# A change to a kernel

A Trainium2 kernel in raw Bass. Each change is traced through the code before it is run; then its result is given, and at the end why.

## The inputs

From the reference program:

~~~python
kernel_name = 'mk_seq_preln_d1_jaxref_r4_9e9750'
~~~

The reference program's inputs, by name, type and shape:

~~~text
L0_attn_X: float32 [2, 2048, 256]
L0_attn_Wq: float32 [256, 256]
L0_attn_Wv: float32 [256, 256]
L0_attn_q_norm_w: float32 [16, 16]
L0_attn_v_norm_w: float32 [16, 16]
L0_ffn_Wg: float32 [256, 32]
L0_ffn_W1: float32 [32, 256, 128]
L0_ffn_W2: float32 [32, 128, 256]
L0_ffn_W3: float32 [32, 256, 128]
L0_ffn_Ws1: float32 [256, 256]
L0_ffn_Ws2: float32 [256, 256]
L0_ffn_Ws3: float32 [256, 256]
~~~

## The kernel

This version passes the check below. Parts that the changes do not touch are left out, as marked.

~~~python
from contextlib import ExitStack
import concourse.bass as bass
from concourse import mybir
F32 = mybir.dt.float32
F16 = mybir.dt.float16
I32 = mybir.dt.int32
U32 = mybir.dt.uint32
ALU = mybir.AluOpType
ACT = mybir.ActivationFunctionType
AX_X = mybir.AxisListType.X
P = 128
LN_EPS = 1e-5
# ... lines 13 to 19 left out
        self.r3 = t % 3
        self.r4 = t % 4
        self.r8 = t % 8
        self.p = t // 2
        self.pb = self.p % 2
def pipelined(n, depth, step):
    for i in range(n + depth):
        def tile_of(skew, more=0):
            return Tile(i - skew) if 0 <= i - skew < n + more else None
# ... lines 29 to 31 left out
def wait(eng, sem, count, most=None):
    if count > 0:
        eng.wait_ge(sem, count if most is None else min(count, most))
def build(nc, X, Wq, Wv, q_norm_w, v_norm_w, Wg, W1, W2, W3, Ws1, Ws2, Ws3, out):
    B, L, D = X.shape
    H, d = q_norm_w.shape
# ... lines 38 to 41 left out
    NT = T // P
    NTB = L // P
    KC = D // P
    FC = FS // P
# ... lines 46 to 51 stand in the diff
    PADS_FROM = 8
    PADS_BY = PADS_FROM + 48
    NE = 3 * (E + 1)
    STR = T + P
    RW = D + E + E
    DST = D + E
    ROWS = T * TOP_K
    NR = 2 * H + 2
    EARLY = 5
    AHEAD1 = 5
    LAG = 3
    HG = P // d
    NP_ = H // 2
    PB = 24
    ZC = 32
# ... lines 67 to 76 stand in the diff
        return P + 2 * (j - NU) + h if mixed(j) else j
    def mixed_among(n):
# ... lines 79 to 89 left out
    ctx = ExitStack()
    with ctx:
        def sb(name, shape, dt=F32):
            return ctx.enter_context(nc.sbuf_tensor(name, shape, dt))
        def pb(name):
            return ctx.enter_context(nc.psum_tensor(name, [P, 512], F32))
        def sem(name):
            return ctx.enter_context(nc.semaphore(name))
# ... lines 98 to 102 left out
        xall = sb("xall", [P, NT, D])
# ... lines 104 to 108 left out
        ident = sb("ident", [P, P])
        tri = sb("tri", [P, P])
        wqc = sb("wqc", [P, KC])
        wvc = sb("wvc", [P, KC])
# ... lines 113 to 116 left out
        head_mask = sb("head_mask", [P, KC, P])
# ... lines 118 to 132 left out
        mv2, mv1 = mv[:, 0:8], mv[:, 8:8 + NT]
# ... lines 134 to 141 left out
        st2 = sb("st2", [P, 6])
        nb = sb("nb", [P, 2, 2])
        ss = sb("ss", [P, 4, NR])
        rr = sb("rr", [P, 2, NR])
# ... lines 146 to 149 left out
        w_bd = sb("w_bd", [P, 2, KC * P])
# ... lines 151 to 165 left out
        cut = [0]
        def part(width):
# ... lines 168 to 180 stand in the diff
        wq_in = s_sb.rearrange("p j g r l -> p (j g r l)")[:, 0:512].rearrange("p (k c) -> p k c", k=2)
        wv_in = s_sb.rearrange("p j g r l -> p (j g r l)")[:, 512:1024].rearrange("p (k c) -> p k c", k=2)
# ... lines 183 to 186 left out
        xr = xg
# ... lines 188 to 195 left out
        def w13_staged(j):
# ... lines 197 to 233 left out
        blk = sb("blk", [P, 2])
        ejc = sb("ejc", [P, 2])
# ... lines 236 to 256 stand in the diff
        y_out = [sem(f"y_out{b}") for b in range(8)]
        parts_in = [sem(f"parts_in{b}") for b in range(PB)]
# ... lines 259 to 261 left out
        QT = TG // P
        HEAD_CONSTS = 13
# ... lines 264 to 270 stand in the diff
        def _(sp):
            sp.dma_start(xall[:, 0:4, :], x_tiles[:, 0:4, :]).then_inc(S["x_first"], 16)
            sp.dma_start(wq_in, Wq.rearrange("(k p) c -> p k c", p=P)).then_inc(S["w_in"], 16)
            sp.dma_start(wv_in, Wv.rearrange("(k p) c -> p k c", p=P)).then_inc(S["w_in"], 16)
            sp.dma_start(xall[:, 4:8, :], x_tiles[:, 4:8, :]).then_inc(S["x_second"], 16)
            for wc, w in ((wqc, q_norm_w), (wvc, v_norm_w)):
# ... lines 277 to 300 left out
            def store_pad(e):
                sp.reg_load(pad_at[e % 4], pad_i[0:1, e:e + 1])
                at = nc.s_assert_within(sp.snap(pad_at[e % 4]), 0, E * STR, skip_runtime_bounds_check_because="a place of the table")
# ... lines 304 to 307 left out
            for j in range(NJ):
# ... lines 309 to 312 left out
                if mixed(j):
                    for h in range(2):
                        r = block_at[(2 * j + h) % 4]
                        sp.reg_load(r, brow[0:1, column(j, h):column(j, h) + 1])
                        at = nc.s_assert_within(sp.snap(r), 0, E * STR, skip_runtime_bounds_check_because="a half block of the table")
                        sp.dma_start(xg[h * HB:(h + 1) * HB, j % 8, :], xs[bass.ds(at, HB)]).then_inc(loaded[j % 8], 16)
                else:
                    r = block_at[j % 4]
                    sp.reg_load(r, brow[0:1, column(j):column(j) + 1])
                    at = nc.s_assert_within(sp.snap(r), 0, E * STR, skip_runtime_bounds_check_because="a block of the table")
# ... lines 323 to 343 left out
        def _(pool):
            def pool_wait(sem, count):
                wait(pool, sem, count)
            pool.memset(ident[:], 0.0).then_inc(S["ident_done"], 1)
            pool.wait_ge(S["ident_done"], 1)
            pool.affine_select(out=ident[:], in_=ident[:], compare_op=ALU.not_equal, fill=1.0, base=0,
                               pattern=[[-1, P]], channel_multiplier=1).then_inc(S["ident_done"], 1)
            c = [0]
            def chain(ins):
                c[0] += 1
                ins.then_inc(S["consts_pool"], 1)
                pool.wait_ge(S["consts_pool"], c[0])
# ... lines 356 to 368 left out
            chain(pool.affine_select(out=tri[:], in_=tri[:], compare_op=ALU.is_ge, fill=0.0, base=0,
                                     pattern=[[1, P]], channel_multiplier=-1))
            chain(pool.memset(head_mask[:], 1.0))
            for base, mult in ((0, 1), (d - 1, -1)):
                for g in range(KC):
                    v = head_mask[:, g, :].rearrange("p (h e) -> p h e", e=d)
                    chain(pool.affine_select(out=v, in_=v, compare_op=ALU.is_ge, fill=0.0, base=base,
                                             pattern=[[-d * mult, HG], [0, d]], channel_multiplier=mult))
# ... lines 377 to 382 left out
            chain(pool.affine_select(out=tri16[:], in_=tri16[:], compare_op=ALU.is_ge, fill=0.0, base=-1,
                                     pattern=[[1, P]], channel_multiplier=-1))
# ... lines 385 to 388 left out
            def scatter(a, k):
                pool.indirect_dma_start(out=xs, out_offset=bass.IndirectOffsetOnAxis(ap=posi[:, a.r8, k:k + 1], axis=0),
                                        in_=xr[:, a.r8, :], in_offset=None).then_inc(scattered[a.r8], 16)
            def step(tile_of):
                if (a := tile_of(9)) is not None:
                    pool_wait(S["xr_done"], a.t + 1)
                    pool_wait(S["prob_done"], a.p + 1)
                    pool_wait(S["dest_done"], a.t + 1)
                    pool_wait(S["pos_done"], a.p + 1)
# ... lines 398 to 408 stand in the diff
                    scatter(a, 3)
            pipelined(NT, 9, step)
            pool.wait_ge(S["ys_zeroed"], 16 * ZC)
            for j in range(NJ):
                pool.wait_ge(S["y_done"], j + 1)
                wait(pool, S["y2_done"], mixed_among(j + 1))
# ... lines 415 to 421 left out
        def _(act):
            act.preload_act_table_set("natural_log_exp_and_others")
            def normalise(t):
                if t < EARLY:
                    wait(act, S["nb1_done"], (t + 2) // 3 + 1)
                    bias, scale = nb1[:, t:t + 1], rs1[:, t:t + 1]
# ... lines 428 to 447 stand in the diff
                if (a := tile_of(6)) is not None:
                    wait(act, S["x2T_ps"], a.t + 1)
                    wait(act, S["xnT_ps"], a.t + 6, NT)
                    act.copy(x2T_all[:, :, a.t * P:(a.t + 1) * P], pT0[:, 0:D].rearrange("p (g m) -> p g m", g=KC)
                             ).then_inc(S["x2T_done"], 1)
                    if a.t == NT - 2:
                        act.wait_ge(S["ot_ps"], NT)
                        act.dma_start(w2[:], W2.rearrange("e p c -> p e c")).then_inc(S["w2_in"], 16)
                if (a := closing(tile_of(8))) is not None:
                    wait(act, S["nmx_done"], a.p + 1)
# ... lines 458 to 486 stand in the diff
                    wait(act, S["vm_done"], a.p)
                    act.copy(rk[:].rearrange("p h e -> p (h e)"), pT0[:, D:D + 2 * E]).then_inc(S["rk_done"], 1)
                if (a := closing(tile_of(7))) is not None:
# ... lines 490 to 492 left out
                    act.copy(lg[:, a.pb].rearrange("p h e -> p (h e)"), pT0[:, P:P + 2 * E]).then_inc(S["lg_done"], 1)
                if (a := closing(tile_of(6))) is not None:
# ... lines 495 to 502 stand in the diff
                    first = 0 if a.t < NT else 2 * H
                    wait(act, S["ss_done"], a.t + 1, NT)
                    wait(act, S["var2_done"], a.t + 1 - LAG)
                    act.activation(lnm[:, first:NR], ss[:, a.r4, first:NR], ACT.Ln, bias=eps_col[:]).then_inc(S["ln_done"], 1)
                if (a := closing(tile_of(7))) is not None:
                    wait(act, S["max_done"], 2 * a.p + 2)
                    act.activation(nmx[:, a.pb, :], m8[:, :, 0], ACT.Copy, scale=-1.0).then_inc(S["nmx_done"], 1)
                if (a := tile_of(1, LAG)) is not None:
                    first = 0 if a.t < NT else 2 * H
                    wait(act, S["ln_done"], a.t + 1)
                    wait(act, S["rms_done"], a.t)
                    act.activation(guess[:, first:NR], lnm[:, first:NR], ACT.Exp, scale=-0.5).then_inc(S["guess_done"], 1)
                if (a := closing(tile_of(7))) is not None:
                    wait(act, S["nmx_done"], a.p + 1)
# ... lines 517 to 530 stand in the diff
                wait(act, S["h_ps"], FC * g + m + 1)
# ... lines 532 to 621 left out
        def _(pe):
# ... lines 623 to 630 left out
            for k in range(KC):
                for n, w in enumerate((wq_in, wv_in)):
                    for o in range(KC):
                        at = n * D + o * P
# ... lines 635 to 637 left out
            def shared_half(g, m, n):
                for k in range(KC):
                    last = pe.matmul(h_bank(g, m, n)[:], ws13[:, k, n, m * P:(m + 1) * P],
                                     x2T_all[:, k, g * TG:(g + 1) * TG], start=(k == 0), stop=(k == KC - 1))
                if n == 1:
                    last.then_inc(S["h_ps"], 1)
            def shared_h(g, m):
                pe.wait_ge(S["gsh_done"], FC * (g - 1) + m + 1)
                shared_half(g, m, 0)
                shared_half(g, m, 1)
            def shared_z(g):
                pe.wait_ge(S["gsh_done"], FC * (g + 1))
                for q in range(QT):
                    wait(pe, S["z_done"], min(QT * g + q - 1, QT * LATE))
                    wait(pe, S["summed"], QT * (g - LATE) + q - 1)
                    for m in range(FC):
# ... lines 654 to 744 stand in the diff
                if (a := closing(tile_of(5))) is not None:
# ... lines 746 to 753 stand in the diff
                            last = pe.matmul(pT0[32 * j:32 * j + 32, 0:P], wg[:, k, :],
                                             x2T_all[:, k, (a.t - 1 + h) * P:(a.t + h) * P], start=True, stop=True,
                                             skip_group_check=True)
# ... lines 757 to 790 stand in the diff
            pe.matmul(pT0[:, 0:E], ones16[:], mcum[:, 0, 0, :], start=True, stop=True).then_inc(S["cnt_ps"], 1)
            pe.wait_ge(S["x2T_done"], NT)
            pe.wait_ge(S["silu_done"], 1)
            shared_half(1, 1, 1)
            pe.wait_ge(S["silu_done"], 2)
            shared_half(2, 0, 0)
# ... lines 797 to 891 left out
        def _(dve):
            c = [0]
            def chain(ins):
                c[0] += 1
                ins.then_inc(S["consts_dve"], 1)
                dve.wait_ge(S["consts_dve"], c[0])
# ... lines 898 to 948 left out
            dve.wait_ge(S["consts_pool"], HEAD_CONSTS + 1)
            dve.wait_ge(S["wc_in"], 64)
            dve.wait_ge(S["ident_done"], 2)
            halves = ident[:].rearrange("p (h k e) -> p h k e", h=2, k=KC)
            chain(dve.tensor_tensor(pick.rearrange("p (h e) -> p h e", h=2), halves[:, :, 0, :], halves[:, :, 1, :], ALU.add))
            for r in range(2):
# ... lines 955 to 968 stand in the diff
                    wait(dve, S["rank_ps"], a.p)
                    dve.tensor_tensor(mcum[:, 1 - a.pb, 0, :], mcum[:, a.pb, 1, :], mask[:, a.pb, 1, :], ALU.add
                                      ).then_inc(S["mcum_done"], 1)
                if (a := tile_of(5)) is not None:
                    wait(dve, S["rms_done"], a.t + 1 + LAG)
                    wait(dve, S["xr_done"], a.t - 1)
                    wait(dve, S["xn_done"], a.t - 2 + AHEAD1 + 1, NT)
                    if a.t + AHEAD1 < NT:
                        dve.scalar_tensor_tensor(out=nb[:, a.b, :], in0=pair(a.t, 0), scalar=-1.0, in1=rr[:, (a.t + LAG) % 2, 2 * H:NR],
                                                 op0=ALU.mult, op1=ALU.mult).then_inc(S["nb2_done"], 1)
                    else:
                        dve.scalar_tensor_tensor(out=nb[:, a.b, 0:1], in0=mv2[:, a.t % 8, 0:1], scalar=-1.0,
                                                 in1=rr[:, (a.t + LAG) % 2, 2 * H:2 * H + 1], op0=ALU.mult, op1=ALU.mult
# ... lines 982 to 1012 stand in the diff
                if (a := tile_of(4)) is not None:
                    wait(dve, S["mean2"], a.t + 1)
                    wait(dve, S["ln_done"], a.t)
                    if a.t + AHEAD1 < NT:
                        wait(dve, S["mean1"], a.t + AHEAD1 + 1)
                        dve.tensor_scalar(ss[:, (a.t + LAG) % 4, 2 * H:NR], pair(a.t, 1), LN_EPS - RMS_EPS, None, ALU.add
                                          ).then_inc(S["var2_done"], 1)
# ... lines 1020 to 1025 stand in the diff
                    dve.tensor_reduce(ss[:, a.r4, 0:2 * H], sq.rearrange("p (h e) -> p h e", e=d), AX_X, ALU.add
                                      ).then_inc(S["ss_done"], 1)
                if (a := closing(tile_of(7))) is not None:
                    wait(dve, S["lg_done"], a.p + 1)
                    wait(dve, S["nmx_done"], a.p)
                    dve.max(m8[:, 0, :], lg[:, a.pb, 0, :]).then_inc(S["max_done"], 1)
# ... lines 1032 to 1035 left out
                if (a := closing(tile_of(8))) is not None:
                    wait(dve, S["rin_done"], a.p + 1)
                    wait(dve, S["xr_done"], a.t + 1)
                    dve.tensor_tensor(xr[:, a.r8 - 1:a.r8 + 1, D:D + E], ex[:, a.pb], rin[:].unsqueeze(2).to_broadcast([P, 2, E]),
                                      ALU.mult).then_inc(S["prob_done"], 1)
                if (a := closing(tile_of(7))) is not None:
                    wait(dve, S["lg_done"], a.p + 1)
                    wait(dve, S["nmx_done"], a.p)
                    dve.max(m8[:, 1, :], lg[:, a.pb, 1, :]).then_inc(S["max_done"], 1)
# ... lines 1045 to 1059 stand in the diff
                    wait(dve, S["max_done"], 2 * a.p + 2)
                    dve.tensor_copy(v8[:, :, 0:TOP_K], m8[:, :, 0:TOP_K]).then_inc(S["v8_done"], 1)
                if (a := tile_of(1, LAG)) is not None:
                    cols = slice(0 if a.t < NT else 2 * H, NR)
                    wait(dve, S["guess_done"], a.t + 1)
                    dve.scalar_tensor_tensor(out=newt[:, 0, cols], in0=ss[:, a.r4, cols], scalar=RMS_EPS, in1=guess[:, cols],
# ... lines 1066 to 1096 left out
                if (a := closing(tile_of(8))) is not None:
                    wait(dve, S["mask_done"], a.p + 1)
                    dve.tensor_tensor_scan(xr[:, a.r8, DST:DST + E], ones_f[:, 0:E], mask[:, a.pb, 1, :],
                                           dst_f[:, a.t:a.t + 1], ALU.mult, ALU.add).then_inc(S["dest_done"], 1)
                if (a := closing(tile_of(7))) is not None:
                    wait(dve, S["repl_done"], 2 * a.p + 2)
                    wait(dve, S["rank_ps"], a.p - 1)
                    dve.tensor_tensor(mask[:, a.pb], lgr[:], lg[:, a.pb], ALU.not_equal).then_inc(S["mask_done"], 1)
# ... lines 1105 to 1119 stand in the diff
                wait(dve, S["z_ps"], QT * (g - 1))
                dve.tensor_tensor(gsh[:, g % 2, m, :], sg[:, m, :], h_bank(g, m, 1)[:], ALU.mult).then_inc(S["gsh_done"], 1)
# ... lines 1122 to 1137 left out
                dve.tensor_tensor(xall[:, t, :], xall[:, t, :], parts_bank(t)[:, 0:D], ALU.add).then_inc(S["half_sum"], 1)
                wait(dve, S["half_sum"], t + 1)
                dve.tensor_tensor(xall[:, t, :], xall[:, t, :], parts_bank(t)[:, D:2 * D], ALU.add).then_inc(S["added"], 1)
# ... lines 1141 to 1217 left out
                    dve.tensor_copy(geT[:, a.b, :], (pT1, pO)[a.b][:, 0:P]).then_inc(S["gT_done"], 1)
# ... lines 1219 to 1221 left out
                        dve.tensor_tensor(sg[:, 0, :], sg[:, 0, :], h_bank(NPRE, 0, 1)[:], ALU.mult).then_inc(S["kept"], 1)
# ... lines 1223 to 1327 left out
~~~

## The check

Each version is built for the chip and then run in the instruction-level simulator with its race detector on. The run must end, and the outputs must be finite and agree with the reference within bounds. A version can fail by a data race, a semaphore race, a deadlock, NaN or inf, wrong values, a read of memory that it has not written, or a refusal by the build. The simulator fills memory that was never written with NaN and refuses most reads of bytes that still belong to an earlier tile.

## Change 1, to the kernel above

~~~diff
--- before.py
+++ after.py
@@ -46,6 +46,7 @@
     PAIRS = T * TOP_K
     CAP = CAP_FACTOR * PAIRS // E
     HB = P // 2
+    CH = P // 2
     NM = E // 2
     NU = PAIRS // P
     NJ = NU + NM
@@ -67,10 +68,10 @@
     TG = 512
     NG = T // TG
     assert D == 256 and d == 16 and F == 128 and FS == 256 and E == 32
-    def banks_copied(t):
-        return t
-    def banks_masked(t):
-        return 3 * t
+    def scores_masked(t):
+        return 2 * t
+    def states_summed(t, c=0):
+        return 2 * t + c
     def mixed(j):
         return j >= NU
     def column(j, h=0):
@@ -168,13 +169,13 @@
             cut[0] += width
             assert cut[0] <= E * D
             return arena[:, cut[0] - width:cut[0]]
-        s_sb = part(2048).rearrange("p (j g r l) -> p j g r l", j=4, g=2, r=2)
+        s_sb = part(1024).rearrange("p (j g r l) -> p j g r l", j=4, g=2, r=2)
         sq = part(512)
         qm = part(512).rearrange("p (r g l) -> p r g l", r=2, g=2)
         qn = part(512).rearrange("p (b c) -> p b c", b=2)
         qT = part(512).rearrange("p (b g l) -> p b g l", b=2, g=2)
         vp = part(2 * NP_ * 3 * d).rearrange("p (b n k e) -> p b n k e", b=2, n=NP_, k=3)
-        xn = part(3 * 256).rearrange("p (b c) -> p b c", b=3)
+        xn = part(4 * 256).rearrange("p (b c) -> p b c", b=4)
         xnT = part(3 * 256).rearrange("p (b g m) -> p b g m", b=3, g=2)
         oT = part(256).rearrange("p (g l) -> p g l", g=2)
         wqv = part(KC * 512).rearrange("p (k c) -> p k c", k=KC)
@@ -236,21 +237,27 @@
         erow = head_mask[0:1].rearrange("p g c -> p (g c)").bitcast(I32)
         brow = w_bd[0:1, 0, :].bitcast(I32)
         pT0, pT1, pQV, pO = pb("pT0"), pb("pT1"), pb("pQV"), pb("pO")
-        pS = [pb(f"pS{j}") for j in range(4)]
-        early = {(1, 0, 0): pQV, (1, 0, 1): pO, (1, 1, 0): pT1, (1, 1, 1): pS[0], (2, 0, 0): pS[2], (2, 0, 1): pS[1],
-                 (2, 1, 0): pS[3], (2, 1, 1): pT1, (3, 0, 0): pS[2], (3, 0, 1): pS[3],
+        pS_all = ctx.enter_context(nc.psum_tensor("pS", [P, 4, 512], F32))
+        pS = [pS_all[:, j, :] for j in range(4)]
+        pQT, pOT = pS_all[:, 1, 256:512], pS_all[:, 0, 256:512]
+        pO_chunks = pS_all[:, 2:4, 256:256 + KC * CH].rearrange("p c (g l) -> p c g l", g=KC)
+        early = {(0, 0, 0): pS[1], (0, 0, 1): pS[3], (0, 1, 0): pS[2], (0, 1, 1): pS[0],
+                 (1, 0, 0): pQV, (1, 0, 1): pO, (1, 1, 0): pT1, (1, 1, 1): pS[1], (2, 0, 0): pS[2], (2, 0, 1): pS[3],
+                 (2, 1, 0): pS[0], (2, 1, 1): pT1, (3, 0, 0): pS[2], (3, 0, 1): pS[3],
                  (3, 1, 0): pT0, (3, 1, 1): pQV}
+        def carry(b, c):
+            return w_bd[:, b, c * P:(c + 1) * P].rearrange("p (g j e) -> p g j e", g=KC, j=2)
         def h_bank(g, m, n):
             return early.get((g, m, n), pS[2 * m + n])
         names = """x_first x_second x_third x_rest w_in wc_in wg_in ident_done consts_pool consts_dve zeros_dve wt_ps wt_done
             stats1 mean1 var1_done rstd1 nb1_done xn_done xnT_ps xnT_done qv_ps sq_done ss_done ln_done guess_done newta newtb rms_done
-            qn_done v_done qT_ps qm_done qT_done state_ps state_done scores_ps masked o1_ps o_ps oT_done
+            qn_done v_done qT_ps qm_done qT_done state_ps carried scores_ps masked o1_ps o_ps oT_done
             ot_ps x2_done stats2 mean2 var2_done nb2_done xr_done x2T_ps x2T_done lgT_ps lgT_done logits_ps
             lg_done max_done nmx_done v8_done repl_done exp_done rin_done prob_done mask_done
             mcum_done rank_ps rk_done vm_done p8_done pos_done dest_done ys_zeroed
             w13_in w2_in ws_in h_ps silu_done gsh_done z_ps z_done
             cnt_ps tabs pads_known spare_stored tab_blk row_ps erow_done brow_done
-            xT_ps xT_done hb_ps sge_done ge_done gT_ps gT_done y_ps y_done parts_sum parts_copied half_sum added summed s_copied masked_pool padded w13_staged w2_staged y2_done kept""".split()
+            xT_ps xT_done hb_ps sge_done ge_done gT_ps gT_done y_ps y_done parts_sum parts_copied half_sum added summed padded w13_staged w2_staged y2_done kept""".split()
         S = {n: sem(n) for n in names}
         scattered = [sem(f"scattered{b}") for b in range(8)]
         loaded = [sem(f"loaded{b}") for b in range(8)]
@@ -264,7 +271,7 @@
         ROOTS = [(0, 1), (1, 3), (4, EARLY - 4)]
         LATE = NG - 2
         POOL_CONSTS = 19
-        DVE_CONSTS = 20
+        DVE_CONSTS = 22
         NP2 = NT // 2
         block = ctx.enter_context(nc.Block())
         @block.sync
@@ -398,11 +405,6 @@
                     scatter(a, 0)
                 if (a := tile_of(9)) is not None:
                     scatter(a, 1)
-                if (a := tile_of(2)) is not None:
-                    pool_wait(S["s_copied"], banks_copied(a.t) + 1)
-                    v = s_sb[:, 1].rearrange("p g r l -> p (g r) l")
-                    pool.affine_select(out=v, in_=v, compare_op=ALU.is_ge, fill=0.0, base=0,
-                                       pattern=[[0, 4], [1, P]], channel_multiplier=-1).then_inc(S["masked_pool"], 1)
                 if (a := tile_of(9)) is not None:
                     scatter(a, 2)
                 if (a := tile_of(9)) is not None:
@@ -428,20 +430,16 @@
                 else:
                     wait(act, S["nb2_done"], t - AHEAD1 + 1)
                     bias, scale = nb[:, (t - AHEAD1) % 2, 1:2], rr[:, (t - AHEAD1 + LAG) % 2, NR - 1:NR]
-                wait(act, S["state_ps"], t - 2)
-                act.activation(xn[:, t % 3, :], xall[:, t, :], ACT.Identity, bias=bias, scale=scale).then_inc(S["xn_done"], 1)
+                wait(act, S["state_ps"], states_summed(t - 3))
+                act.activation(xn[:, t % 4, :], xall[:, t, :], ACT.Identity, bias=bias, scale=scale).then_inc(S["xn_done"], 1)
             normalise(0)
             for k in range(KC):
                 act.wait_ge(S["wt_ps"], k + 1)
                 act.copy(wqv[:, k, :], (pT0, pT1)[k][:]).then_inc(S["wt_done"], 1)
-            def copy_scores(a, j):
-                wait(act, S["scores_ps"], 4 * a.t + j + 1)
-                wait(act, S["o_ps"], a.t)
-                act.copy(s_sb[:, j].rearrange("p g r l -> p (g r l)"), pS[j][:]).then_inc(S["s_copied"], 1)
             def step(tile_of):
                 if (a := tile_of(1)) is not None:
                     wait(act, S["xnT_ps"], a.t + 1)
-                    wait(act, S["scores_ps"], 4 * (a.t - 2))
+                    wait(act, S["scores_ps"], a.t - 2)
                     act.copy(xnT[:, a.r3], pT0[:, D:2 * D].rearrange("p (g m) -> p g m", g=KC)).then_inc(S["xnT_done"], 1)
                     if a.t == 0:
                         normalise(1)
@@ -458,29 +456,29 @@
                     wait(act, S["prob_done"], a.p - 1)
                     act.activation(ex[:, a.pb, 1, :], lg[:, a.pb, 1, :], ACT.Exp, bias=nmx[:, a.pb, 1:2], scale=1.0,
                                    accum_out=se[:, a.pb, 1:2]).then_inc(S["exp_done"], 1)
-                if (a := tile_of(3)) is not None:
-                    copy_scores(a, 1)
+                if (a := tile_of(0)) is not None and a.t > 1:
+                    normalise(a.t)
+                if (a := tile_of(5)) is not None:
+                    wait(act, S["nb2_done"], a.t + 1)
+                    wait(act, scattered[a.r8], 64 * (a.t // 8))
+                    act.activation(xr[:, a.r8, 0:D], xall[:, a.t, :], ACT.Identity, bias=nb[:, a.b, 0:1],
+                                   scale=rr[:, (a.t + LAG) % 2, 2 * H:2 * H + 1]).then_inc(S["xr_done"], 1)
                 if (a := tile_of(2)) is not None:
                     wait(act, S["qT_ps"], a.t + 1)
-                    wait(act, S["scores_ps"], 4 * a.t)
+                    wait(act, S["scores_ps"], a.t)
                     for r in range(2):
                         for g in range(KC):
-                            last = act.activation(qm[:, r, g, :], pT0[:, g * P:(g + 1) * P], ACT.Copy,
+                            last = act.activation(qm[:, r, g, :], pQT[:, g * P:(g + 1) * P], ACT.Copy,
                                                   scale=mwq[:, r, g:g + 1])
                     last.then_inc(S["qm_done"], 1)
                 if (a := tile_of(2)) is not None:
                     wait(act, S["qT_ps"], a.t + 1)
                     wait(act, S["o1_ps"], a.t - 1)
-                    act.copy(qT[:, a.b], pT0[:, 0:D].rearrange("p (g m) -> p g m", g=KC)).then_inc(S["qT_done"], 1)
-                if (a := tile_of(5)) is not None:
-                    wait(act, S["nb2_done"], a.t + 1)
-                    wait(act, scattered[a.r8], 64 * (a.t // 8))
-                    act.activation(xr[:, a.r8, 0:D], xall[:, a.t, :], ACT.Identity, bias=nb[:, a.b, 0:1],
-                                   scale=rr[:, (a.t + LAG) % 2, 2 * H:2 * H + 1]).then_inc(S["xr_done"], 1)
+                    act.copy(qT[:, a.b], pQT.rearrange("p (g m) -> p g m", g=KC)).then_inc(S["qT_done"], 1)
                 if (a := tile_of(1)) is not None:
                     wait(act, S["qv_ps"], a.t + 1)
                     wait(act, S["ss_done"], a.t)
-                    act.activation(sq, pQV[:], ACT.Square, scale=float(d) ** -0.5).then_inc(S["sq_done"], 1)
+                    act.activation(sq, (pQV, pO)[a.b][:], ACT.Square, scale=float(d) ** -0.5).then_inc(S["sq_done"], 1)
                 if (a := closing(tile_of(8))) is not None:
                     wait(act, S["rank_ps"], a.p + 1)
                     wait(act, S["lgT_ps"], a.p + 2, NP2)
@@ -495,8 +493,15 @@
                     wait(act, S["lgT_ps"], a.p + 1)
                     wait(act, S["logits_ps"], a.p)
                     act.copy(lgT[:], pT0[:, 0:P]).then_inc(S["lgT_done"], 1)
-                if (a := tile_of(0)) is not None and a.t > 1:
-                    normalise(a.t)
+                if (a := tile_of(3)) is not None:
+                    wait(act, S["o_ps"], a.t + 1)
+                    wait(act, S["ot_ps"], a.t)
+                    if a.t == 0:
+                        act.wait_ge(S["wc_in"], 64)
+                    for g in range(KC):
+                        last = act.activation(oT[:, g, :].rearrange("p (c l) -> p c l", c=2), pO_chunks[:, :, g, :], ACT.Copy,
+                                              scale=wvc[:, g:g + 1])
+                    last.then_inc(S["oT_done"], 1)
                 if (a := tile_of(1, LAG)) is not None:
                     if a.t == 0:
                         act.wait_ge(S["consts_dve"], DVE_CONSTS)
@@ -517,14 +522,6 @@
                     wait(act, S["prob_done"], a.p - 1)
                     act.activation(ex[:, a.pb, 0, :], lg[:, a.pb, 0, :], ACT.Exp, bias=nmx[:, a.pb, 0:1], scale=1.0,
                                    accum_out=se[:, a.pb, 0:1]).then_inc(S["exp_done"], 1)
-                if (a := tile_of(3)) is not None:
-                    wait(act, S["o_ps"], a.t + 1)
-                    wait(act, S["ot_ps"], a.t)
-                    if a.t == 0:
-                        act.wait_ge(S["wc_in"], 64)
-                    for g in range(KC):
-                        last = act.activation(oT[:, g, :], pO[:, g * P:(g + 1) * P], ACT.Copy, scale=wvc[:, g:g + 1])
-                    last.then_inc(S["oT_done"], 1)
             pipelined(NT, 8, step)
             act.preload_act_table(ACT.Silu)
             def half_silu(g, m):
@@ -654,91 +651,100 @@
                         last = pe.matmul((pQV, pO)[q % 2][:, 0:D], gsh[:, g % 2, m, q * P:(q + 1) * P], ws2[:, m, :],
                                          start=(m == 0), stop=(m == FC - 1))
                     last.then_inc(S["z_ps"], 1)
+            def add_to_state(a, c):
+                wait(pe, S["v_done"], a.t + 1)
+                wait(pe, S["carried"], states_summed(a.t, c))
+                for g in range(KC):
+                    for j in range(4):
+                        last = pe.matmul(pT1[32 * j:32 * j + 32, g * 2 * d:(g + 1) * 2 * d],
+                                         xn[c * CH:(c + 1) * CH, a.r4, g * P + 32 * j:g * P + 32 * j + 32],
+                                         vp[c * CH:(c + 1) * CH, a.b, 4 * g + j, 0:3:2, :],
+                                         start=(a.t % NTB == 0 and c == 0 and g == 0), stop=True, skip_group_check=True)
+                last.then_inc(S["state_ps"], 1)
             def step(tile_of):
                 if (a := tile_of(5)) is not None:
                     if a.t == NT - 3:
-                        pe.wait_ge(S["masked"], banks_masked(NT))
-                        pe.wait_ge(S["s_copied"], banks_copied(NT))
+                        pe.wait_ge(S["masked"], scores_masked(NT))
                         shared_half(0, 0, 0)
                     wait(pe, S["xr_done"], a.t + 1)
-                    wait(pe, S["qT_done"], a.t + 4, NT)
-                    wait(pe, S["qm_done"], a.t + 4, NT)
                     wait(pe, S["lg_done"], (a.t - 1) // 2)
                     wait(pe, S["rk_done"], (a.t - 2) // 2)
                     wait(pe, S["lgT_done"], a.t // 2)
+                    wait(pe, S["x2T_done"], a.t)
+                    wait(pe, S["xnT_done"], a.t + 5, NT)
                     for c in range(KC):
                         last = pe.transpose(pT0[:, c * P:(c + 1) * P], xr[:, a.r8, c * P:(c + 1) * P], ident[:])
                     last.then_inc(S["x2T_ps"], 1)
                     if a.t == NT - 2:
                         shared_half(0, 1, 0)
                     if a.t == NT - 1:
+                        pe.wait_ge(S["x2_done"], NT)
                         shared_half(0, 1, 1)
                 if (a := tile_of(0)) is not None:
                     wait(pe, S["xn_done"], a.t + 1)
-                    wait(pe, S["qT_done"], a.t - 1)
-                    wait(pe, S["qm_done"], a.t - 1)
+                    wait(pe, S["xnT_done"], a.t)
+                    wait(pe, S["x2T_done"], a.t - 5)
                     for g in range(KC):
-                        last = pe.transpose(pT0[:, D + g * P:D + (g + 1) * P], xn[:, a.r3, g * P:(g + 1) * P], ident[:])
+                        last = pe.transpose(pT0[:, D + g * P:D + (g + 1) * P], xn[:, a.r4, g * P:(g + 1) * P], ident[:])
                     last.then_inc(S["xnT_ps"], 1)
                 if (a := tile_of(2)) is not None:
                     if a.t == 0:
                         pe.wait_ge(S["consts_dve"], DVE_CONSTS)
                     wait(pe, S["qm_done"], a.t + 1)
-                    wait(pe, S["masked"], banks_masked(a.t))
-                    wait(pe, S["s_copied"], banks_copied(a.t))
+                    wait(pe, S["qT_done"], a.t + 1)
+                    wait(pe, S["oT_done"], a.t)
+                    wait(pe, S["x2_done"], a.t - 1)
                     for g in range(KC):
-                        for j in range(4):
-                            last = pe.matmul(pS[j][:, g * 256:(g + 1) * 256], xnT[32 * j:32 * j + 32, a.r3, g, :],
-                                             qm[32 * j:32 * j + 32, :, g, :], start=(g == 0), stop=True,
-                                             skip_group_check=True)
-                            if g == KC - 1:
-                                last.then_inc(S["scores_ps"], 1)
-                if (a := tile_of(3)) is not None:
-                    wait(pe, S["oT_done"], a.t + 1)
-                    for g in range(KC):
-                        last = pe.transpose(pO[:, D + g * P:D + (g + 1) * P], oT[:, g, :], ident[:])
-                    last.then_inc(S["ot_ps"], 1)
-                    if a.t == NT - 2:
-                        pe.wait_ge(S["state_done"], NT - 1)
-                        shared_half(1, 1, 0)
-                    if a.t == NT - 1:
-                        shared_half(0, 0, 1)
+                        for c in range(2):
+                            for j in range(4):
+                                last = pe.matmul(pS[j][c * CH:(c + 1) * CH, g * P:(g + 1) * P],
+                                                 xnT[32 * j:32 * j + 32, a.r3, g, c * CH:(c + 1) * CH],
+                                                 qm[32 * j:32 * j + 32, :, g, c * CH:(c + 1) * CH],
+                                                 start=(g == 0), stop=True, skip_group_check=True)
+                    last.then_inc(S["scores_ps"], 1)
+                if (a := tile_of(0)) is not None:
+                    wait(pe, S["xnT_done"], a.t + 1)
+                    wait(pe, S["qn_done"], a.t - 1)
+                    wait(pe, S["v_done"], a.t - 1)
+                    pe.matmul((pQV, pO)[a.b][:], xnT[:, a.r3, 0, :], wqv[:, 0, :], start=True, stop=False)
                 if (a := tile_of(1)) is not None:
                     if a.t == 0:
                         keep_busy(2, 512)
                     wait(pe, S["qn_done"], a.t + 1)
-                    wait(pe, S["x2T_done"], a.t - 3)
-                    wait(pe, S["xnT_done"], a.t + 2, NT)
+                    wait(pe, S["masked"], scores_masked(a.t - 1) + 1)
                     for g in range(KC):
-                        last = pe.transpose(pT0[:, g * P:(g + 1) * P], qn[:, a.b, g * P:(g + 1) * P], ident[:])
+                        last = pe.transpose(pQT[:, g * P:(g + 1) * P], qn[:, a.b, g * P:(g + 1) * P], ident[:])
                     last.then_inc(S["qT_ps"], 1)
                     if a.t == NT - 1:
                         pe.wait_ge(S["ws_in"], 48)
-                        pe.wait_ge(S["v_done"], NT)
+                        pe.wait_ge(S["v_done"], NT - 1)
                         shared_half(1, 0, 0)
                 if (a := tile_of(0)) is not None:
-                    wait(pe, S["xnT_done"], a.t + 1)
-                    wait(pe, S["qn_done"], a.t)
-                    wait(pe, S["v_done"], a.t)
-                    for k in range(KC):
-                        last = pe.matmul(pQV[:], xnT[:, a.r3, k, :], wqv[:, k, :], start=(k == 0), stop=(k == KC - 1))
-                    last.then_inc(S["qv_ps"], 1)
+                    pe.matmul((pQV, pO)[a.b][:], xnT[:, a.r3, 1, :], wqv[:, 1, :], start=False, stop=True).then_inc(S["qv_ps"], 1)
+                if (a := tile_of(3)) is not None:
+                    wait(pe, S["oT_done"], a.t + 1)
+                    wait(pe, S["masked"], scores_masked(a.t + 1) + 1, scores_masked(NT))
+                    for g in range(KC):
+                        last = pe.transpose(pOT[:, g * P:(g + 1) * P], oT[:, g, :], ident[:])
+                    last.then_inc(S["ot_ps"], 1)
+                    if a.t == NT - 1:
+                        shared_half(0, 0, 1)
                 if (a := closing(tile_of(6))) is not None:
                     if a.t == NT - 1:
-                        pe.wait_ge(S["x2_done"], NT)
+                        pe.wait_ge(S["v_done"], NT)
                         shared_half(1, 0, 1)
                     wait(pe, S["lgT_done"], a.p + 1)
                     wait(pe, S["x2T_done"], a.t + 2, NT)
-                    wait(pe, S["qT_done"], a.t + 6, NT)
-                    wait(pe, S["qm_done"], a.t + 6, NT)
+                    wait(pe, S["xnT_done"], a.t + 7, NT)
                     pe.matmul(pT0[:, P:P + 2 * E], lgT[:], pick, start=True, stop=True).then_inc(S["logits_ps"], 1)
                 if (a := closing(tile_of(7))) is not None:
+                    if a.t == 1:
+                        pe.wait_ge(S["consts_pool"], POOL_CONSTS)
                     wait(pe, S["mask_done"], a.p + 1)
                     wait(pe, S["mcum_done"], 2 * a.p + 1)
                     wait(pe, S["lg_done"], a.p + 1)
                     wait(pe, S["x2T_done"], a.t + 3, NT)
-                    wait(pe, S["qT_done"], a.t + 7, NT)
-                    wait(pe, S["qm_done"], a.t + 7, NT)
+                    wait(pe, S["xnT_done"], a.t + 8, NT)
                     pe.matmul(pT0[:, D:D + 2 * E], tri16[:], mask[:, a.pb].rearrange("p h e -> p (h e)"), start=True, stop=False)
                     pe.matmul(pT0[:, D:D + 2 * E], ones16[:], mcum[:, a.pb].rearrange("p h e -> p (h e)"), start=False, stop=True
                               ).then_inc(S["rank_ps"], 1)
@@ -746,8 +752,7 @@
                     if a.t == 1:
                         pe.wait_ge(S["wg_in"], 16)
                     wait(pe, S["x2T_done"], a.t + 1)
-                    wait(pe, S["qT_done"], a.t + 5, NT)
-                    wait(pe, S["qm_done"], a.t + 5, NT)
+                    wait(pe, S["xnT_done"], a.t + 6, NT)
                     for h in range(2):
                         for k in range(KC):
                             j = KC * h + k
@@ -757,34 +762,35 @@
                     last.then_inc(S["lgT_ps"], 1)
                 if (a := tile_of(2)) is not None:
                     wait(pe, S["qT_done"], a.t + 1)
-                    wait(pe, S["state_done"], a.t)
-                    wait(pe, S["x2_done"], a.t)
+                    wait(pe, S["carried"], states_summed(a.t, 1))
+                    wait(pe, S["masked"], scores_masked(a.t + 1))
                     for g in range(KC):
-                        for j in range(4):
-                            at = g * P + 32 * j
-                            last = pe.matmul(pO[32 * j:32 * j + 32, g * P:(g + 1) * P], w_bd[:, a.b, at:at + 32], qT[:, a.b, g, :],
-                                             start=(g == 0), stop=False, skip_group_check=True)
+                        for turn in range(2):
+                            for j in range(4):
+                                i = j // 2
+                                c = (i + turn) % 2
+                                last = pe.matmul(pO_chunks[32 * j:32 * j + 32, c, g, :], carry(a.b, c)[i * CH:(i + 1) * CH, g, j % 2, :],
+                                                 qT[i * CH:(i + 1) * CH, a.b, g, c * CH:(c + 1) * CH],
+                                                 start=(g == 0), stop=False, skip_group_check=True)
                     last.then_inc(S["o1_ps"], 1)
                 if (a := tile_of(2)) is not None and a.t < NT - 1:
-                    wait(pe, S["v_done"], a.t + 1)
-                    wait(pe, S["state_done"], a.t)
-                    for g in range(KC):
-                        for j in range(4):
-                            last = pe.matmul(pT1[32 * j:32 * j + 32, g * 2 * d:(g + 1) * 2 * d],
-                                             xn[:, a.r3, g * P + 32 * j:g * P + 32 * j + 32], vp[:, a.b, 4 * g + j, 0:3:2, :],
-                                             start=(a.t % NTB == 0 and g == 0), stop=True, skip_group_check=True)
-                    last.then_inc(S["state_ps"], 1)
+                    add_to_state(a, 1)
                 if (a := tile_of(2)) is not None:
-                    wait(pe, S["v_done"], a.t + 1)
-                    wait(pe, S["masked"], banks_masked(a.t + 1))
-                    wait(pe, S["masked_pool"], banks_copied(a.t + 1))
+                    pe.wait_ge(S["o1_ps"], a.t + 1)
                     for g in range(KC):
                         for r in range(2):
-                            for j in range(4):
-                                last = pe.matmul(pO[32 * j:32 * j + 32, g * P:(g + 1) * P],
-                                                 vp[:, a.b, 4 * g + j, r:r + 2, :], s_sb[:, j, g, r, :],
-                                                 start=False, stop=(r == 1), skip_group_check=True)
+                            for c in range(2):
+                                for j in range(4):
+                                    last = pe.matmul(pO_chunks[32 * j:32 * j + 32, c, g, :],
+                                                     vp[c * CH:(c + 1) * CH, a.b, 4 * g + j, r:r + 2, :],
+                                                     s_sb[c * CH:(c + 1) * CH, j, g, r, :],
+                                                     start=False, stop=(r == 1), skip_group_check=True)
                     last.then_inc(S["o_ps"], 1)
+                if (a := tile_of(1)) is not None:
+                    add_to_state(a, 0)
+                if (a := tile_of(2)) is not None and a.t == NT - 1:
+                    pe.wait_ge(S["carried"], states_summed(NT - 1, 1))
+                    shared_half(1, 1, 0)
             pipelined(NT, 7, step)
             pe.wait_ge(S["mcum_done"], NT)
             pe.wait_ge(S["rk_done"], NP2)
@@ -955,14 +961,31 @@
                 chain(dve.tensor_scalar(mwq[:, r, :], wqc[:], par_f[:, r:r + 1], None, ALU.mult))
             for g in range(KC):
                 chain(dve.tensor_scalar(head_mask[:, g, :], head_mask[:, g, :], wqc[:, g:g + 1], None, ALU.mult))
+            chain(dve.tensor_copy(head_mask[CH:P, :, 0:CH], head_mask[CH:P, :, CH:P]))
+            chain(dve.tensor_copy(tri[CH:P, 0:CH], tri[CH:P, CH:P]))
             chain(dve.tensor_copy(padrow[:, DST:DST + E], pdst_i[:]))
             assert c[0] == DVE_CONSTS
             bias1(2)
-            def mask_scores(a, j):
-                wait(dve, S["scores_ps"], 4 * a.t + j + 1)
+            def mask_scores(a, half):
+                banks = slice(2 * half, 2 * half + 2)
+                wait(dve, S["scores_ps"], a.t + 1)
                 wait(dve, S["o_ps"], a.t)
-                dve.tensor_tensor(s_sb[:, j].rearrange("p g r l -> p (g r) l"), pS[j][:].rearrange("p (n l) -> p n l", l=P),
-                                  tri[:].unsqueeze(1).to_broadcast([P, 4, P]), ALU.mult).then_inc(S["masked"], 1)
+                dve.tensor_tensor(s_sb[:, banks].rearrange("p j g r l -> p j (g r) l"),
+                                  pS_all[:, banks, 0:4 * CH].rearrange("p j (n l) -> p j n l", l=CH),
+                                  tri[:, 0:CH].unsqueeze(1).unsqueeze(1).to_broadcast([P, 2, 4, CH]), ALU.mult).then_inc(S["masked"], 1)
+            def carry_state(t, c):
+                if c == 0:
+                    wait(dve, S["state_ps"], states_summed(t))
+                    wait(dve, S["o1_ps"], t - 1)
+                else:
+                    wait(dve, S["state_ps"], states_summed(t, 1))
+                    wait(dve, S["o1_ps"], t - 1)
+                if c == 0 and t % NTB == 0:
+                    dve.memset(carry(t % 2, 0), 0.0).then_inc(S["carried"], 1)
+                else:
+                    dve.tensor_tensor(carry(t % 2, c),
+                                      pT1[:, 0:KC * 2 * d].rearrange("p (g e) -> p g e", g=KC).unsqueeze(2).to_broadcast([P, KC, 2, 2 * d]),
+                                      head_mask[:, :, 0:CH].rearrange("p g (j e) -> p g j e", j=2), ALU.mult).then_inc(S["carried"], 1)
             def step(tile_of):
                 if (a := closing(tile_of(9))) is not None:
                     wait(dve, S["mcum_done"], 2 * a.p + 1)
@@ -982,31 +1005,38 @@
                                                  ).then_inc(S["nb2_done"], 1)
                 if (a := tile_of(3)) is not None:
                     mask_scores(a, 0)
-                if (a := tile_of(4)) is not None:
-                    wait(dve, S["ot_ps"], a.t + 1)
-                    dve.tensor_tensor(xall[:, a.t, :], xall[:, a.t, :], pO[:, D:2 * D], ALU.add).then_inc(S["x2_done"], 1)
+                if (a := tile_of(2)) is not None:
+                    wait(dve, S["rms_done"], a.t + 1)
+                    wait(dve, S["o_ps"], a.t - 1)
+                    wait(dve, S["state_ps"], states_summed(a.t - 1))
+                    dve.tensor_tensor(vp[:, a.b, :, 0:3:2, :], (pQV, pO)[a.b][:, D:2 * D].rearrange("p (n r e) -> p n r e", r=2, e=d),
+                                      rr[:, a.b, H:2 * H].rearrange("p (n r) -> p n r", r=2).unsqueeze(3).to_broadcast([P, NP_, 2, d]),
+                                      ALU.mult).then_inc(S["v_done"], 1)
+                if (a := tile_of(3)) is not None:
+                    carry_state(a.t, 1)
+                if (a := tile_of(3)) is not None:
+                    mask_scores(a, 1)
                 if (a := closing(tile_of(8))) is not None:
                     wait(dve, S["mask_done"], a.p + 1)
                     wait(dve, S["mcum_done"], 2 * a.p)
                     wait(dve, S["rank_ps"], a.p - 1)
                     dve.tensor_tensor(mcum[:, a.pb, 1, :], mcum[:, a.pb, 0, :], mask[:, a.pb, 0, :], ALU.add
                                       ).then_inc(S["mcum_done"], 1)
-                if (a := tile_of(3)) is not None:
-                    mask_scores(a, 3)
-                if (a := tile_of(4)) is not None:
-                    wait(dve, S["x2_done"], a.t + 1)
-                    dve.bn_stats(st2[:], xall[:, a.t, :]).then_inc(S["stats2"], 1)
-                if (a := tile_of(3)) is not None:
-                    mask_scores(a, 2)
-                if (a := tile_of(4)) is not None:
-                    wait(dve, S["stats2"], a.t + 1)
-                    dve.bn_aggr(mv2[:, a.t % 8, :], st2[:]).then_inc(S["mean2"], 1)
                 if (n := tile_of(-6)) is not None:
                     if n.t == 8:
                         dve.wait_ge(S["x_third"], 16)
                     if n.t == 16:
                         dve.wait_ge(S["x_rest"], 16)
                     stats1(n.t)
+                if (a := tile_of(4)) is not None:
+                    wait(dve, S["ot_ps"], a.t + 1)
+                    dve.tensor_tensor(xall[:, a.t, :], xall[:, a.t, :], pOT, ALU.add).then_inc(S["x2_done"], 1)
+                if (a := tile_of(4)) is not None:
+                    wait(dve, S["x2_done"], a.t + 1)
+                    dve.bn_stats(st2[:], xall[:, a.t, :]).then_inc(S["stats2"], 1)
+                if (a := tile_of(4)) is not None:
+                    wait(dve, S["stats2"], a.t + 1)
+                    dve.bn_aggr(mv2[:, a.t % 8, :], st2[:]).then_inc(S["mean2"], 1)
                 if (a := closing(tile_of(8))) is not None:
                     wait(dve, S["exp_done"], 2 * a.p + 2)
                     dve.reciprocal(rin[:], se[:, a.pb, :]).then_inc(S["rin_done"], 1)
@@ -1020,6 +1050,8 @@
                     else:
                         dve.tensor_scalar(ss[:, (a.t + LAG) % 4, 2 * H:2 * H + 1], mv2[:, a.t % 8, 1:2], LN_EPS - RMS_EPS, None, ALU.add
                                           ).then_inc(S["var2_done"], 1)
+                if (a := tile_of(3)) is not None and a.t < NT - 1:
+                    carry_state(a.t + 1, 0)
                 if (a := tile_of(1)) is not None:
                     wait(dve, S["sq_done"], a.t + 1)
                     wait(dve, S["ln_done"], a.t - 3)
@@ -1045,15 +1077,6 @@
                 if (a := closing(tile_of(8))) is not None:
                     wait(dve, S["vm_done"], a.p + 1)
                     dve.max(p8[:, 0, :], vm[:, 0, :]).then_inc(S["p8_done"], 1)
-                if (a := tile_of(3)) is not None and a.t < NT - 1:
-                    wait(dve, S["state_ps"], a.t + 1)
-                    wait(dve, S["o1_ps"], a.t)
-                    if (a.t + 1) % NTB == 0:
-                        dve.memset(w_bd[:, 1 - a.b, :], 0.0).then_inc(S["state_done"], 1)
-                    else:
-                        dve.tensor_tensor(w_bd[:, 1 - a.b, :].rearrange("p (g j c) -> p g j c", g=KC, j=4),
-                                          pT1[:, 0:KC * 2 * d].rearrange("p (g c) -> p g c", g=KC).unsqueeze(2).to_broadcast([P, KC, 4, 2 * d]),
-                                          head_mask[:].rearrange("p g (j c) -> p g j c", j=4), ALU.mult).then_inc(S["state_done"], 1)
                 if (n := tile_of(-6)) is not None:
                     mean1(n.t)
                 if (a := closing(tile_of(7))) is not None:
@@ -1105,15 +1128,8 @@
                 if (a := tile_of(1)) is not None:
                     wait(dve, S["rms_done"], a.t + 1)
                     wait(dve, S["qT_ps"], a.t - 1)
-                    dve.tensor_tensor(qn[:, a.b, :].rearrange("p (h e) -> p h e", e=d), pQV[:, 0:D].rearrange("p (h e) -> p h e", e=d),
+                    dve.tensor_tensor(qn[:, a.b, :].rearrange("p (h e) -> p h e", e=d), (pQV, pO)[a.b][:, 0:D].rearrange("p (h e) -> p h e", e=d),
                                       rr[:, a.b, 0:H].unsqueeze(2).to_broadcast([P, H, d]), ALU.mult).then_inc(S["qn_done"], 1)
-                if (a := tile_of(1)) is not None:
-                    wait(dve, S["rms_done"], a.t + 1)
-                    wait(dve, S["o_ps"], a.t - 1)
-                    wait(dve, S["state_ps"], a.t - 1)
-                    dve.tensor_tensor(vp[:, a.b, :, 0:3:2, :], pQV[:, D:2 * D].rearrange("p (n r e) -> p n r e", r=2, e=d),
-                                      rr[:, a.b, H:2 * H].rearrange("p (n r) -> p n r", r=2).unsqueeze(3).to_broadcast([P, NP_, 2, d]),
-                                      ALU.mult).then_inc(S["v_done"], 1)
             pipelined(NT, 9, step)
             def half_gate(g, m):
                 wait(dve, S["silu_done"], FC * g + m + 1)
~~~

### Trace

1. Hunks in order.
- `CH` = 64. `scores_masked(t)` = 2t and `states_summed(t,c)` = 2t+c replace the old counts.
- `s_sb` shrinks from 2048 to 1024 columns; `xn` gets four slots.
- `pS_all` is one tensor of four banks. `pOT` is bank 0 cols 256:512, `pQT` is bank 1 cols 256:512, `pO_chunks` is banks 2 and 3 cols 256:384. `early` is remapped, and `carry(b,c)` views `w_bd`.
- Semaphore `carried` replaces `state_done`; `s_copied` and `masked_pool` go. `DVE_CONSTS` becomes 22.
- Pool loses its `affine_select`.
- ACT: new `normalise` wait, moved `normalise`, `xr` and `oT`, no `copy_scores`, `sq` from `(pQV, pO)[a.b]`.
- PE: `add_to_state`, chunked scores, split qv, `pQT`/`pOT` transposes, chunked o1 and o, moved shared halves.
- DVE: two copies into `head_mask` and `tri`, two-bank `mask_scores`, `carry_state`, `v` moved to `tile_of(2)`.

2. Sizes. `s_sb` is 4·2·2·64 = 1024, and `wq_in` and `wv_in` take 0:512 and 512:1024 of it, an exact fit. The arena shrinks by 1024 and grows by 256. PSUM stays at eight banks: pT0, pT1, pQV, pO and four in `pS_all`. `pO_chunks` splits 128 columns as g=2, l=64. The two added `chain` calls match 20 to 22.

3. Masks. `tri` keeps col − p ≥ 0. Chunk 1 has keys on partitions 64..127 and queries 64..127; `tri[CH:P, 0:CH]` receives cols 64:128, so row 64+x keeps l ≥ x. `head_mask[CH:P, :, 0:CH]` likewise gets its own diagonal half. `mask_scores` reads [P,2,4,64] on all operands, with one PSUM input. Other uses of `tri` are not printed.

4. Does the chunked state compute the same result? `add_to_state(t,c)` raises `state_ps` to 2t+c+1. The first `carry_state` is (0,1), so `carried` becomes 1, then (1,0) gives 2 and (1,1) gives 3: after (t,c) it is 2t+c.
- `add_to_state(t,c)` waits `carried` ≥ 2t+c, so pT1 has been read first. `carry_state(t,c)` waits `state_ps` ≥ 2t+c, so every earlier chunk is summed. For (0,1) that is 1, from add(0,0).
- At t = NTB, `carry(b,0)` is memset and add has `start` at c=0, g=0, which clears the quadrant's bits; g=1 overwrites, and c=1 accumulates.
- Last: add(NT-1,0) gives 2NT-1, which is what `carry_state(NT-1,1)` waits for. `shared_half(1,1,0)` then takes pT1 after `carried` ≥ 2NT-1.
- Tile 0 reads `carry(0,0)` with no carry written. The old code likewise let tile 0 read `w_bd` at `state_done` 0; the initial zeroing lines are left out.

5. Accumulation bits. The Trainium skill's PSUM page says `first_mm` clears the whole bank on the quadrants written. Scores clear banks 0 to 3, including the bits under `pO_chunks`. Is an o group open then? PE order in step i is scores(i-2), qv first, qT(i-1), qv second, ot(i-3), o1(i-2), add(i-2,1), o(i-2), add(i-1,0). No scores fall between o1 and o. In o1 each (c,j) at g=0 occurs once: turn 0 gives j=0,1→c=0 and j=2,3→c=1, and turn 1 swaps them. The g=1 columns find clear bits. The qv group has its bank to itself across the interleaved transpose.

6. Row tiles. Scores: bank j always takes rows 32j. o1: quadrant j always takes row half j//2. o: bank 2+c takes rows 64c, which changes row tile in some quadrants, and `pe.wait_ge(S["o1_ps"], a.t + 1)` stands between. In o1, two row halves may meet in one bank but in different quadrants. The vendor text on that page is broader (whole bank), while its measured collision is bank × quadrant. This stays a small doubt. In pT1, c=0 and c=1 are separated by the `carried` wait, whose writer waited for the previous `state_ps`.

7. Bank sharing between engines, middle tile t=10 (PE step 12).
- scores(10) waits `qm_done` and `qT_done` ≥ 11 (bank 1 read by ACT), `oT_done` ≥ 10 (banks 2, 3, tile 9), `x2_done` ≥ 9 (bank 0, tile 8). Masks of tile 9 were awaited by o1(9) at 20.
- qT(11) writes bank 1 after `masked` ≥ 21, which is mask(10,0). ot(9) writes bank 0 after the same 21.
- o1(10) writes banks 2, 3 after `masked` ≥ 22.
- ACT reading `pQT`(11) follows qT(11), hence mask(10,0); mask(11,0) needs scores(11), which needs that ACT read. ACT oT(9) precedes scores(10), hence mask(10,1). No pair is open.

8. pT0 without the q transposes. x2T(i-5) waits xnT copy i-1, x2T copy i-6, and `lg`, `rk`, `lgT`. xnT(i) follows; ACT's x2T copy waits `xnT_ps` ≥ t+6, so PE has finished there. lgT waits `xnT_done` a.t+6, logits a.t+7, rank a.t+8, all equal to i+1. The rk read waits `lgT_ps` ≥ p+2, so lgT in the same step is past.

9. Buffers. `xn` slot t%4: last reader add(t-4,1) gives 2(t-3), the value waited. `xnT` slot: scores(t-3) gives t-2. `vp`: o(t-2) and add(t-2,1) give t-1 and 2(t-1). `w_bd`: o1(t-2) gives t-1. `s_sb`: `o_ps` ≥ t. The qv bank parity waits `v_done`, `qn_done` ≥ t-1, matching tile t-2. `rr[a.b]` in step t+2 is read before rms(t+2) in step t+3. `pool` used to carry the order for `tri16`; the new `POOL_CONSTS` wait replaces it.

10. Deadlock? PE step t+2 needs for qv the xnT copy of ACT step t+3, hence all of ACT step t+2: oT(t-1) from o(t-1) in PE t+1, xr(t-3) from nb2 in DVE t+2, ss(t+1). DVE t+2 needs ot(t-2) and add(t-1,1), both PE t+1. Rank(t-5) needs mcum in DVE t+3, now behind v(t+1), carry(t,1), mask(t,1); these need rms(t+1), add(t,0), scores(t), all issued before rank. add(t+1,0) needs carry(t+1,0), which needs add(t,1) and ot(t-1), both earlier in PE t+2. No cycle.

11. Tail. (0,0,0) in pS[1] after `masked` 2NT; (0,0,1) in pS[3] and (0,1,0) in pS[2] after `oT_done` NT; (0,1,1) in pS[0] after `x2_done` NT. (1,0,0) in pQV needs tile NT-2, `v_done` NT-1; (1,0,1) in pO needs NT. (1,1,1) reuses pS[1] after silu 1; (2,0,0) reuses pS[2] after silu 2. (3,0,1) in pS[3] now follows (2,0,1), needing gsh 5, which `shared_h` would wait for; its actual call lines are left out. `h_ps` order stays (0,0), (0,1), (1,0).

12. `keep_busy(2, 512)` in step 1 now runs while pO holds the first half of qv(1). Its bank is in left-out lines, so nothing can be concluded.

13. Weighing. No printed line leads to a fault. The riskiest new access is the transpose into `pQT`, beside scores that DVE is reading; `wait(pe, S["masked"], scores_masked(a.t - 1) + 1)` closes it. Remaining risk lies in the unseen `keep_busy` target, the group-3 waits and row tiles meeting in one bank. The forecast is a pass.

Verdict before the run: it passes the check (chance of passing: 77 in 100).

### Result

The version failed with a data race.

~~~text
PsumBankConflict: PSUM bank conflict (core 0): PE WRITE(pS) and the earlier DVE READ(pS) both use PSUM bank 4, partitions 0-31, and nothing orders them: the earlier instruction is DVE instruction #777 and engine PE is only synchronized with DVE instructions through #776.
Prior Instruction I-18385 : DVE TensorTensor wait:S[ot_ps]>=31 out=[dt.float32@xall_set+7680:[[8192, 128], [1, 256]]] in=[dt.float32@xall_set+7680:[[8192, 128], [1, 256]], dt.float32@pS_set+256:[[2048, 128], [1, 256]]] op=AluOpType.add  update:S[x2_done]++1
Current Instruction I-12402 :  PE Matmult wait:S[masked]>=64 out=[dt.float32@pS_set+256:[[2048, 128], [1, 128]]] in=[dt.float32@ident_set:[[128, 128], [1, 128]], dt.float32@w2_set+5632:[[8192, 128], [1, 128]]] start_tensor_calc=True stop_tensor_calc=True is_transpose=True tile_size=(128, 128) tile_position=(0, 0) 
~~~

## Trying a fix

PE's write is `ot(31)` into `pOT`, in PSUM bank 4 (`pS` bank 0); its wait is `masked` ≥ 64. DVE #777 is `x2(30)`, which waits `ot_ps` ≥ 31 and still reads that bank. For t < 31, `scores_masked(a.t + 1) + 1` names `mask(t+1,0)` of DVE step t+4, after `x2(t-1)` of step t+3. At t = 31 the cap `scores_masked(NT)` turns 65 into 64, `mask(31,1)`, which precedes `x2(30)` within DVE step 34. So the change's capped wait on the new `pOT` set the fault off; step 7 traced a middle tile only. PE has to wait for `x2(t-1)` before the transpose. A later `masked` count does not exist. The uncapped `pQT` wait and the scores' `x2_done` wait need no change.

~~~diff
--- before.py
+++ after.py
@@ -725,4 +725,5 @@
                     wait(pe, S["oT_done"], a.t + 1)
                     wait(pe, S["masked"], scores_masked(a.t + 1) + 1, scores_masked(NT))
+                    wait(pe, S["x2_done"], a.t)
                     for g in range(KC):
                         last = pe.transpose(pOT[:, g * P:(g + 1) * P], oT[:, g, :], ident[:])
~~~

For `ot(31)` the added wait is `x2_done` ≥ 31, so `x2(30)`, instruction #777, has ended before PE writes bank 4. Earlier tiles already had that order. `x2(30)` needs `ot(30)` and DVE work fed by PE through step 33, nothing behind the new wait, so no deadlock appears; `x2(t)` increments only after `ot(t)`. The remaining risk is a later fault that this one hid, likely in the remapped `early` banks, whose callers are partly left out. Chance of passing: 85 in 100.

The patched version passed the check.

The run confirms that one direct wait before the transpose into `pOT` closes the race, and the check found no second fault behind it; the patched version was not run on a chip. The patch cures the fault: for earlier tiles the wait asks for an order that already held, and at the last tile it gives up only the unsafe overlap of the transpose with the addition.

## Why change 1 failed

An engine may write a PSUM bank, in a given quadrant of partitions, only after another engine's earlier read of that bank and quadrant has finished; a wait on another tile's progress serves only while that progress implies the read. Before change 1, o1 for tile 31 carried `wait(pe, S["x2_done"], a.t)`, which asked for the end of `x2(30)` one PE step before the transpose; the change removed it. By the Trainium skill's PSUM page, a chip raises `PSUM_COLLISION` when the two overlap, and the read mostly returns wrong data.

The trace in hindsight. Step 7 holds for the middle tile that it names, and is wrong where its "No pair is open" is taken from tile 10 to every tile. It recorded "ot(9) writes bank 0 after the same 21" and let that stand for every t. For tile 9 it holds, also because scores(10) had already waited for `x2_done` ≥ 9. Step 11 went through the tail's shared halves, including pS[0] after `x2_done` NT, but never the last transpose into `pOT`.

The cap `scores_masked(NT)` in the printed wait should have prompted a run at t = 31. The removed o1 line `wait(pe, S["x2_done"], a.t)` was not followed either; scores' `a.t - 1` gives only 30.

Step 6's row-tile doubt and step 12's `keep_busy` doubt were not what the run reported, and the patched version leaves both places as they are. Step 13's "No printed line leads to a fault" is false too: the capped wait before the last transpose is printed.

To carry over. When a wait on a later tile's progress stands in for a direct wait on a buffer's reader, evaluate it at the last tile too, where the count may be capped and the next tile's instructions do not exist, against the reader's place in its engine's order.
